# Factorization-machine kernel using Winograd block products with split-fp32r matmuls: closure binding in the product loop and the dependency list for the weight-square scaling

A Trainium2 kernel in Tile, reviewed for correctness before it was run.

## The reference

~~~python
import numpy as np
import jax
import jax.numpy as jnp
def _softmax(x, axis=-1):
    return jax.nn.softmax(x, axis=axis)
def _gelu(x):
    return jax.nn.gelu(x, approximate=True)
def _silu(x):
    return jax.nn.silu(x)
def _sigmoid(x):
    return jax.nn.sigmoid(x)
def _layernorm(x, axis=-1, eps=1e-5):
    m = jnp.mean(x, axis=axis, keepdims=True)
    v = jnp.var(x, axis=axis, keepdims=True)
    return (x - m) / jnp.sqrt(v + eps)
def _scatter_add(tgt, idx, src, axis=0):
    return tgt.at[idx].add(src)
def _segment_sum(src, seg, n):
    return jax.ops.segment_sum(src, seg, n)
kernel_name = 'mk_rec_standalone_d1_rec_572006'
def setup_inputs(seed: int = 0):
    np.random.seed(seed)
    _w = jnp.asarray
    def _rec_inputs():
        import jax
        import jax.numpy as jnp
        _rk = jax.random.key(seed)
        r_x = -0.000520686 + 1.00062 * jax.random.normal(jax.random.fold_in(_rk, 1), (1024, 512), jnp.float32)
        return r_x
    r_x = _rec_inputs()
    def _L0_rec_setup():
        import jax, jax.numpy as jnp
        import numpy as np
        FEATURE_SIZE = 512
        MODEL_SIZE = 512
        EMBEDDING_SIZE = 64
        BATCH = 4096
        key = jax.random.key(seed)
        k_x, k_w, k_lw, k_lb = jax.random.split(key, 4)
        x = jax.random.normal(k_x, (BATCH, FEATURE_SIZE), dtype=jnp.float32)
        weight = jax.random.uniform(k_w, (EMBEDDING_SIZE, FEATURE_SIZE, MODEL_SIZE), dtype=jnp.float32)
        bound = 1.0 / np.sqrt(FEATURE_SIZE)
        lin_w = jax.random.uniform(k_lw, (MODEL_SIZE, FEATURE_SIZE), dtype=jnp.float32, minval=-bound, maxval=bound)
        lin_b = jax.random.uniform(k_lb, (MODEL_SIZE,), dtype=jnp.float32, minval=-bound, maxval=bound)
        return {'x': x, 'weight': weight, 'lin_w': lin_w, 'lin_b': lin_b}
    _L0_rec_all = _L0_rec_setup()
    _L0_rec_in = {k: v for k, v in _L0_rec_all.items() if k in ('weight', 'lin_w', 'lin_b', )}
    del _L0_rec_all
    return {
        "r_x": r_x,
        "L0_rec_weight": _L0_rec_in["weight"],
        "L0_rec_lin_w": _L0_rec_in["lin_w"],
        "L0_rec_lin_b": _L0_rec_in["lin_b"],
    }
def reference(r_x, L0_rec_weight, L0_rec_lin_w, L0_rec_lin_b):
    import jax
    import jax.numpy as jnp
    def _L0_rec_ref(x, weight, lin_w, lin_b):
        import jax, jax.numpy as jnp
        import numpy as np
        FEATURE_SIZE = 512
        MODEL_SIZE = 512
        EMBEDDING_SIZE = 64
        BATCH = 4096
        out_lin = x @ lin_w.T + lin_b
        xv = jnp.einsum('bf,efm->bem', x, weight)
        zp = jnp.einsum('bf,efm->bem', jnp.square(x), jnp.square(weight))
        interaction = 0.5 * jnp.sum(jnp.square(xv) - zp, axis=1)
        return out_lin + interaction
    y = _L0_rec_ref(r_x, L0_rec_weight, L0_rec_lin_w, L0_rec_lin_b)
    return y
~~~

## The kernel before

This version read memory that it had not written, or went out of bounds:

~~~text
RuntimeError: Attempt to read data for psum tensor bank_6_119 (id: 7) accessed memory that's uninitialized
~~~

~~~python
import heapq
from collections import defaultdict
from contextlib import ExitStack
from types import SimpleNamespace
import concourse.bass as bass
import concourse.tile as tile
from concourse import mybir
from concourse.bass import ts
from concourse._compat import with_exitstack
F32 = mybir.dt.float32
F32R = mybir.dt.float32r
AF = mybir.ActivationFunctionType
ALU = mybir.AluOpType
AX = mybir.AxisListType
P = 128
U = 2.0 ** -12
S = 2.0 ** 12
TRIM = 1.0 - 2.0 ** -13
PLAIN = (1,)
LAG = 4
ORDER = (1, 6, 2, 3, 7, 5, 4)
SPLIT = dict.fromkeys(range(1, 8), "POOL")
RAW = {"w11": 2, "w12": 2, "w21": 2, "w22": 1, "T1": 1, "T2": 1}
PIECES, SQ, WSQ = 3, 2, 1
SMALL = {"p1": 4, "w": 4, "v": 2, "p5": 6}
PE, DVE, ACT, POOL, SP = "PE", "DVE", "ACT", "POOL", "SP"
NONE = ""
class Plan:
    HOP = 0.3
    OWN = 0.05
    AHEAD = 50.0
    def __init__(self):
        self.ops = []
        self.writer = {}
        self.readers = defaultdict(list)
    def add(self, costs, emit, reads=(), writes=(), key=None, land=0.0,
            move=0.0, both=False):
        op = SimpleNamespace(
            n=len(self.ops), costs=costs, emit=emit, key=key, land=land, move=move,
            deps=set(), succ=[], latest=None, end=None, both=both, engine=None,
        )
        for r in reads:
            if r in self.writer:
                op.deps.add(self.writer[r])
        for w in writes:
            op.deps.update(self.readers[w])
            if w in self.writer:
                op.deps.add(self.writer[w])
        for r in reads:
            self.readers[r].append(op.n)
        for w in writes:
            self.writer[w], self.readers[w] = op.n, []
        op.deps.discard(op.n)
        self.ops.append(op)
    def order(self):
        ops = self.ops
        chain = sorted((o for o in ops if o.key is not None), key=lambda o: o.key)
        t = 0.0
        for o in chain:
            o.latest = t
            t += o.costs[PE]
        for o in reversed(ops):
            for d in o.deps:
                ops[d].succ.append(o.n)
        waiting = [len(o.succ) for o in ops]
        stack = [o for o in ops if not o.succ]
        while stack:
            o = stack.pop()
            latest = t if o.latest is None else o.latest
            cost = min(o.costs.values()) + o.move + o.land + self.HOP
            for x in o.succ:
                latest = min(latest, ops[x].latest - cost)
            o.latest = latest
            for d in o.deps:
                waiting[d] -= 1
                if not waiting[d]:
                    stack.append(ops[d])
        left = [len(o.deps) for o in ops]
        pending = {e: set() for e in (NONE, PE, ACT, DVE, POOL, SP)}
        free = dict.fromkeys(pending, 0.0)
        running = dict.fromkeys(pending)
        times = [self.HOP]
        done, late, nxt, wire = [], 0.0, 0, 9.0
        def release(o):
            for e in o.costs:
                pending[e].add(o.n)
        def ready(o, e=None):
            at = self.HOP
            for d in o.deps:
                own = ops[d].engine == e and not ops[d].move
                at = max(
                    at, ops[d].end + (self.OWN * (e != PE) if own else self.HOP * (e != NONE))
                )
            return at
        def longer(e, by):
            free[e] += by
            running[e].end += by
            heapq.heappush(times, free[e])
            heapq.heappush(times, running[e].end + self.OWN)
            heapq.heappush(times, running[e].end + self.HOP)
        for o in ops:
            if not left[o.n]:
                release(o)
        def pick(e, now):
            if e == PE:
                if nxt < len(chain):
                    o = chain[nxt]
                    if not left[o.n] and ready(o, PE) <= now + 1e-6:
                        return o
                return None
            at = {n: ready(ops[n], e) for n in pending[e]}
            for n in sorted((n for n in at if at[n] <= now + 1e-6),
                            key=lambda n: (ops[n].latest, n)):
                o = ops[n]
                if e == SP and o.latest - self.AHEAD > now + 1e-6:
                    heapq.heappush(times, o.latest - self.AHEAD)
                    return None
                until = now + o.costs[e]
                if not any(
                    now + 1e-6 < at[u] < until - 0.2
                    and ops[u].latest < o.latest
                    and ops[u].latest + late < until + 0.1
                    for u in at
                ):
                    return o
            return None
        while len(done) < len(ops):
            now = heapq.heappop(times)
            moved = True
            while moved:
                moved = False
                for e in pending:
                    if free[e] > now + 1e-6:
                        continue
                    o = pick(e, now)
                    if o is None:
                        continue
                    moved = True
                    if e == PE:
                        nxt += 1
                        late = max(late, now - o.latest)
                    cost = o.costs[e]
                    if e == DVE and o.both and free[POOL] > now + 0.1:
                        over = free[POOL] - now
                        cost += 0.9 * over
                        longer(POOL, 0.35 * over)
                    elif e == POOL and free[DVE] > now + 0.1 and running[DVE].both:
                        over = free[DVE] - now
                        cost += 0.5 * over
                        longer(DVE, 0.9 * over)
                    free[e] = now + cost
                    running[e], o.engine = o, e
                    o.end = free[e] + o.land
                    if o.move:
                        wire = max(wire, free[e]) + o.move
                        o.end = wire + o.land
                    heapq.heappush(times, free[e])
                    heapq.heappush(times, o.end)
                    heapq.heappush(times, o.end + self.OWN)
                    heapq.heappush(times, o.end + self.HOP)
                    for f in o.costs:
                        pending[f].discard(o.n)
                    done.append((o, e))
                    for x in o.succ:
                        left[x] -= 1
                        if not left[x]:
                            release(ops[x])
        return done
@with_exitstack
def kernel_body(
    ctx: ExitStack,
    tc: tile.TileContext,
    xT: bass.AP,
    weight: bass.AP,
    lin_wT: bass.AP,
    lin_b: bass.AP,
    out: bass.AP,
):
    nc = tc.nc
    NG, NQ, _, NCB, KH, N = weight.shape
    B = xT.shape[1]
    M = out.shape[0]
    NB = B // P
    NK = 2 * KH
    MG = M // NG
    MI = MG // 4
    E = N // MI
    H = B // 2
    HM = M // 2
    NJ = H // P
    NH = NG * NCB
    sb = ctx.enter_context(tc.tile_pool(name="sb", bufs=1))
    dram = ctx.enter_context(
        tc.tile_pool(name="dram", bufs=1, space=bass.MemoryType.DRAM)
    )
    ps = ctx.enter_context(
        tc.tile_pool(name="ps", bufs=1, space=bass.MemoryType.PSUM)
    )
    ctx.enter_context(tc.manual_schedule())
    buf = {}
    def make(name, shape, dtype=F32, pool=sb):
        buf[name] = pool.tile(shape, dtype, tag=name, name=name)[:]
        return name
    def ring_of(names):
        state = [0]
        def take():
            state[0] += 1
            return names[(state[0] - 1) % len(names)]
        return take
    def ring(tag, n, shape, dtype=F32, pool=sb):
        return ring_of([make(f"{tag}_{i}", shape, dtype, pool) for i in range(n)])
    block = [P, KH, N]
    for i in range(1, 8):
        if i in PLAIN:
            make(f"X{i}", block)
        else:
            for z in "HLK":
                make(f"X{i}{z}", block, F32R)
    raw = {q: ring(q, n, block) for q, n in RAW.items()}
    piece = {z: ring(f"p{z}", PIECES, block, F32R) for z in "HLK"}
    square, wsquare = ring("sq", SQ, block), ring("wsq", WSQ, block)
    pairs = (sum(SMALL.values()) + 1) // 2
    small = []
    for i in range(pairs):
        make(f"s{i}", block)
        for k in range(2):
            buf[f"s{i}", k] = buf[f"s{i}"][:, k]
            small.append((f"s{i}", k))
    kept, at = {}, 0
    for n, size in SMALL.items():
        kept[n] = ring_of(small[at:at + size])
        at += size
    banks = ring("bank", 8, [P, N], F32, ps)
    acc_ring = ring("acc", 2, [P, NB, MG])
    make("turned", [P, NB, MG])
    bias = sb.tile([P, M // P], F32, tag="bias", name="bias")
    w2_sum = sb.tile([P, NK, M], F32, tag="w2_sum", name="w2_sum")
    acc_dram = dram.tile([P, M // P, B], F32, tag="accd", name="accd")
    lin_dram = dram.tile([P, M // P, B], F32, tag="lind", name="lind")
    plan = Plan()
    queues = {SP: nc.sync, ACT: nc.scalar}
    PASS = 0.2155
    WHOLE = 0.858
    def f32(n):
        return buf[n].bitcast(F32)
    def act(o, i, func, reads, writes, size=1024, scale=1.0, bias=0.0):
        def emit(_):
            nc.scalar.activation(o, i, func, bias=bias, scale=scale)
        plan.add({ACT: 0.1 + 0.94 * size / 1024}, emit, reads, writes)
    def stt(o, i, scalar, j, op, reads, writes, size=512, both=False, cost=None):
        def emit(_):
            nc.vector.scalar_tensor_tensor(o, i, scalar, j, ALU.mult, op)
        plan.add({DVE: cost or 0.1 + 1.1 * size / 1024}, emit, reads, writes, both=both)
    def dve(o, a, b, sub, reads, writes, size=512, both=False):
        def emit(_):
            (nc.vector.tensor_sub if sub else nc.vector.tensor_add)(o, a, b)
        plan.add({DVE: 0.1 + 1.1 * size / 1024}, emit, reads, writes, both=both)
    def pool(o, a, b, sub, reads, writes, size=1024):
        def emit(_):
            (nc.gpsimd.tensor_sub if sub else nc.gpsimd.tensor_add)(o, a, b)
        plan.add({POOL: 0.14 + 2.25 * size / 1024}, emit, reads, writes)
    def reduce(o, i, reads, writes):
        plan.add(
            {DVE: 1.18},
            lambda _: nc.vector.tensor_reduce(
                o, i.rearrange("p a (m e) -> p a m e", e=E), axis=AX.X, op=ALU.add
            ),
            reads, writes,
        )
    def dma(o, i, reads, writes, move=1.75, on=(SP,)):
        plan.add(dict.fromkeys(on, 0.45), lambda e: queues[e].dma_start(o, i), reads, writes,
                 land=2.0, move=move)
    def dma_add(o, i, reads, writes, move=2.75):
        plan.add(
            {POOL: 0.9}, lambda _: nc.gpsimd.dma_start(o, i, accum_op=ALU.add),
            tuple(reads) + tuple(writes), writes, land=2.5, move=move,
        )
    def used(*names):
        plan.add({NONE: 0.0}, None, (), names)
    x_src = xT.rearrange("(p k) b -> p k b", k=NK)
    lw_src = lin_wT.rearrange("(p k) m -> p k m", k=NK)
    spare = [f"{q}_{RAW[q] - 1}" for q in ("w11", "w12", "w21") if RAW[q] > 1]
    spare += [f"sq_{i}" for i in range(SQ)] + [f"s{i}" for i in reversed(range(pairs))]
    home = {}
    def place_at(n):
        home[n] = spare.pop(0) if n not in home else home[n]
        buf[n] = buf[home[n]]
        return n
    quads = {"A11": (0, 0), "A12": (0, 1), "A21": (1, 0), "A22": (1, 1)}
    OPERAND = {1: "A11", 2: "A12", 4: "A22", 5: "R5", 6: "R6", 7: "R7", 3: "R3"}
    for i, n in OPERAND.items():
        if i in PLAIN:
            home[n] = f"X{i}"
    for n in ("A22", "A12", "A21", "R5", "R6", "R7", "R3", "A11", "lw0", "lw1", "lt0", "lt1",
              "L11", "L22"):
        place_at(n)
    def landing(name, at):
        plan.add({SP: 0.0}, None, (), (name,), land=at - 2 * plan.HOP)
    def load_x(n, k, lo, hi, at):
        r, q = quads[n]
        half = H // 2
        nc.sync.dma_start(
            buf[n][:, k, lo * half:hi * half],
            x_src[:, q * KH + k, r * H + lo * half:r * H + hi * half],
        )
        for u in range(lo, hi):
            landing((n, k, u), at)
    def load_lw(queue, ks, c, at):
        n, k = f"lw{ks[0] // KH}", ks[0] % KH
        queue.dma_start(
            buf[n][:, k:k + len(ks), ts(c, HM)], lw_src[:, ks[0]:ks[0] + len(ks), ts(c, HM)]
        )
        for z in ks:
            landing((n, z % KH, c), at)
    load_x("A11", 0, 0, 1, 3.5)
    load_lw(nc.scalar, [0], 0, 3.5)
    load_x("A11", 0, 1, 2, 3.9)
    load_lw(nc.scalar, [1], 0, 5.2)
    load_x("A11", 1, 0, 2, 5.0)
    load_lw(nc.scalar, [2, 3], 0, 7.2)
    load_x("A12", 0, 0, 2, 6.4)
    load_x("A12", 1, 0, 2, 7.4)
    load_lw(nc.sync, [0, 1], 1, 8.4)
    load_lw(nc.sync, [2, 3], 1, 9.2)
    for at, (n, k) in enumerate((("A22", 0), ("A22", 1), ("A21", 0), ("A21", 1))):
        load_x(n, k, 0, 2, 10.0 + 0.8 * at)
    nc.scalar.dma_start(bias[:], lin_b)
    landing("bias", 9.5)
    nc.scalar.preload_act_table(AF.Square)
    def a_parts(*names):
        return tuple((n, k, u) for n in names if n in quads for k in range(KH) for u in range(2)) + tuple(
            n for n in names if n not in quads)
    def x_sum(o, a, b, kind, writes):
        reads = a_parts(a, b)
        if kind == "a - b":
            dve(buf[o], buf[a], buf[b], True, reads, writes, 1024, True)
        else:
            stt(buf[o], buf[a], -1.0, buf[b], ALU.subtract, reads, writes, 1024, True)
    lw = {(r, c): buf[f"lw{r}"][:, :, ts(c, HM)] for r in range(2) for c in range(2)}
    lw_names = {(r, c): tuple((f"lw{r}", k, c) for k in range(KH)) for r in range(2) for c in range(2)}
    lt = {
        k: buf[f"lt{(k - 1) // 2}"][:, (k - 1) % 2].rearrange("p (k m) -> p k m", k=KH)
        for k in range(1, 5)
    }
    def column_sums(q, t, needs, names, add):
        for k, x, y, r in (
            (1, q[0, 0], q[0, 1], needs[0, 0] + needs[0, 1]),
            (2, t[1], q[1, 1], names[1] + needs[1, 1]),
            (3, q[0, 1], q[1, 1], needs[0, 1] + needs[1, 1]),
            (4, q[1, 0], t[2], needs[1, 0] + names[2]),
        ):
            add(t[k], x, y, r, names[k])
    lt_names = {k: (("lt", k),) for k in range(1, 5)}
    x_sum("R5", "A22", "A21", "a - b", ("R5",))
    column_sums(lw, lt, lw_names, lt_names,
                lambda o, a, b, r, w: dve(o, a, b, False, r, w, 512, True))
    x_sum("R6", "R5", "A11", "-a - b", ("R6",))
    x_sum("R7", "A11", "A21", "a - b", ("R7",))
    x_sum("R3", "R6", "A12", "-a - b", ("R3",))
    for i in (5, 6, 2, 3, 7, 4):
        if i in PLAIN:
            continue
        n, (h, l, k) = OPERAND[i], (f"X{i}{z}" for z in "HLK")
        act(buf[h], buf[n], AF.Copy, a_parts(n), (h,), scale=S * TRIM)
        stt(buf[l], buf[n], S, f32(h), ALU.subtract, a_parts(n) + (h,), (l,), 1024, True)
        stt(buf[k], f32(h), -U, f32(l), ALU.add, (h, l), (k,), 1024, True)
    lhs = {i: (buf[n], a_parts(n)) for i, n in OPERAND.items()}
    def six():
        return [[banks() for _ in range(2)] for _ in range(3)]
    def one_level(p, rhs, left, bank, first, key, by_k=False):
        (b, b_names), (a, a_names) = rhs[p], left[p]
        steps = [(u, k) for k in range(KH) for u in range(2)] if by_k else [
            (u, k) for u in range(2) for k in range(KH)]
        if by_k:
            for at, (u, k) in enumerate(steps):
                for half in range(2):
                    def emit(_, u=u, k=k, half=half):
                        cols = slice(half * H // 2, (half + 1) * H // 2)
                        nc.tensor.matmul(
                            buf[bank[u]][:, cols], b[:, k, ts(u, P)], a[:, k, cols],
                            start=first and k == 0 and half == 0, stop=k == KH - 1,
                            skip_group_check=True,
                        )
                    names = (a_names[2 * k + half],) + (b_names[k],)
                    plan.add({PE: WHOLE / 2}, emit, names + (bank[u],), (bank[u],),
                             key=key + 0.1 * at + 0.05 * half)
            return
        for u in range(2):
            def emit(_, u=u):
                for k in range(KH):
                    nc.tensor.matmul(
                        buf[bank[u]], b[:, k, ts(u, P)], a[:, k, :], start=first and k == 0,
                        stop=k == KH - 1, skip_group_check=True,
                    )
            plan.add({PE: 2 * WHOLE}, emit, a_names + b_names + (bank[u],), (bank[u],),
                     key=key + 0.1 * u)
    def rhs_of(q, q_names, t, t_names):
        r = {p: (q[z], q_names[z]) for p, z in ((1, (0, 0)), (2, (1, 0)), (3, (1, 1)))}
        r.update({p: (t[k], t_names[k]) for p, k in ((5, 1), (6, 2), (7, 3), (4, 4))})
        return r
    f1, f2, f3 = six()
    zero = nc.const_aps.tensor(0.0, [P, N])
    for u in range(2):
        nc.tensor.matmul(
            buf[f2[u]], zero[:, 0:P], zero, start=True, stop=True, skip_group_check=True
        )
    plan.add({PE: 3.0}, None, (), tuple(f2), key=-2000)
    lin_rhs = rhs_of(lw, lw_names, lt, lt_names)
    def lin_copy(n, bank, c, sign):
        for u in range(2):
            act(buf[n][:, u], buf[bank[u]], AF.Identity, (bank[u], "bias"), ((n, u),), 512, sign,
                bias[:, 2 * c + u:2 * c + u + 1])
    def lin_minus(n, bank):
        for u in range(2):
            o = buf[n][:, u]
            dve(o, o, buf[bank[u]], True, ((n, u), bank[u]), ((n, u),))
    def lin_store(n, h, c):
        dma(lin_dram[:, ts(c, 2), ts(h, H)], buf[n], ((n, 0), (n, 1)), (("lind", h, c),))
    one_level(1, lin_rhs, lhs, f1, True, -1000, True)
    for u in range(2):
        act(buf[f2[u]], buf[f1[u]], AF.Copy, (f1[u],), (f2[u],), 512)
    one_level(2, lin_rhs, lhs, f1, False, -990, True)
    lin_copy("L11", f1, 0, 1.0)
    lin_store("L11", 0, 0)
    one_level(5, lin_rhs, lhs, f3, True, -980)
    lin_copy("L22", f3, 1, -1.0)
    one_level(6, lin_rhs, lhs, f2, False, -970)
    buf["L12"] = buf["lw0"]
    used(("L12", 0), ("L12", 1), *lw_names[0, 0], *lw_names[0, 1])
    lin_copy("L12", f2, 1, -1.0)
    one_level(3, lin_rhs, lhs, f3, False, -960)
    lin_minus("L12", f3)
    lin_store("L12", 0, 1)
    one_level(7, lin_rhs, lhs, f2, False, -950)
    lin_minus("L22", f2)
    lin_store("L22", 1, 1)
    one_level(4, lin_rhs, lhs, f2, False, -940)
    buf["L21"] = buf["A21"]
    used(("L21", 0), ("L21", 1), *a_parts("A21"))
    lin_copy("L21", f2, 0, 1.0)
    lin_store("L21", 1, 0)
    owners = defaultdict(list)
    for n, at in home.items():
        owners[at] += list(a_parts(n))
    for r in range(2):
        owners[home[f"lw{r}"]] += [*lw_names[r, 0], *lw_names[r, 1]]
        owners[home[f"lt{r}"]] += [("lt", 2 * r + 1), ("lt", 2 * r + 2)]
    for n, at in (("L11", "L11"), ("L22", "L22"), ("L12", "lw0"), ("L21", "A21")):
        owners[home[at]] += [(n, 0), (n, 1)]
    for at, names in owners.items():
        used(at, (at, 0), (at, 1), *names)
    QUAD = ("w11", "w12", "w21", "w22")
    RHS = {1: "w11", 2: "w21", 3: "w22", 4: "w21", 5: "T1", 6: "T2", 7: "w12"}
    now = {}
    def src(h, q):
        return weight[h // NCB, q][:, h % NCB]
    def load(h, n, q):
        now[h, n] = raw[n]()
        dma(buf[now[h, n]], src(h, q), (), (now[h, n],))
    def load_more(h, n, q):
        o = now[h, n]
        if isinstance(q, str):
            dma_add(buf[o], buf[now[h, q]], (now[h, q],), (o,))
        else:
            dma_add(buf[o], src(h, q), (), (o,))
    def w_squares(h, q):
        row, col = divmod(QUAD.index(q), 2)
        n, sq = now[h, q], wsquare()
        act(buf[sq], buf[n], AF.Square, (n,), (sq,))
        m = (h // NCB) * MG + (2 * col + h % NCB) * MI
        reduce(w2_sum[:, ts(row, KH), m:m + MI], buf[sq], (sq,), (("w2", row, m),))
    def split(n, by):
        h, l, k = (piece[z]() for z in "HLK")
        w = buf[n]
        act(buf[h], w, AF.Copy, (n,), (h,), scale=U * TRIM)
        if by == DVE:
            stt(buf[l], f32(h), -S, w, ALU.add, (n, h), (l,), 1024, True)
        else:
            act(buf[l], w, AF.Copy, (n,), (l,), scale=TRIM)
            pool(buf[l], w, f32(l), True, (n, l), (l,))
        pool(buf[k], f32(h), f32(l), True, (h, l), (k,))
        return h, l, k
    def prepare(h, p):
        if p == 5:
            for q in (0, 1, 3, 2):
                load(h, QUAD[q], q)
            load(h, "T1", 0)
            load_more(h, "T1", 1)
            w_squares(h, "w12")
        if p == 1:
            w_squares(h, "w11")
        if p == 6:
            load(h, "T2", 3)
            load_more(h, "T2", "T1")
            w_squares(h, "w22")
        if p == 2:
            w_squares(h, "w21")
        if p == 7:
            load_more(h, "w12", 3)
        if p == 4:
            load_more(h, "w21", "T2")
        n = now[h, RHS[p]]
        return n if p in PLAIN else split(n, SPLIT[p])
    acc_name = {}
    value = {}
    slot = [0]
    def finish(h, p, j, bank):
        row, col = {2: (0, 0), 3: (0, 1), 4: (1, 0), 7: (1, 1)}[p]
        g = h // NCB
        if j % 2 == 0:
            value["sq"] = square()
        sq = value["sq"]
        act(buf[sq][:, j % 2], buf[bank], AF.Square, (bank,), ((sq, j % 2),), 512)
        if j % 2:
            m, b = (2 * col + h % NCB) * MI, row * NJ + j - 1
            a = acc_name[g]
            reduce(buf[a][:, b:b + 2, m:m + MI], buf[sq], ((sq, 0), (sq, 1)), ((a, b // 2, m),))
    def product(h, p):
        ops = prepare(h, p)
        for j in range(NJ):
            at, bank = slot[0], banks()
            slot[0] += 1
            o, cols = buf[bank], ts(j, P)
            def mm(x, w, first):
                for k in range(KH):
                    nc.tensor.matmul(o, buf[x][:, k, cols], buf[w][:, k, :],
                                     start=first and k == 0, stop=k == KH - 1,
                                     skip_group_check=True)
            addend = {6: "p1", 2: "p1", 3: "w", 7: "w", 4: "v"}.get(p)
            addend = addend and value[addend, h, j]
            if p in PLAIN:
                plan.add({PE: 2 * WHOLE}, lambda _, mm=mm: mm(f"X{p}", ops, True),
                         (f"X{p}", ops), (bank,), key=at)
                if addend:
                    dve(o, o, buf[addend], False, (bank, addend), (bank,))
            else:
                def front(_, mm=mm):
                    mm(f"X{p}H", ops[0], True)
                    mm(f"X{p}L", ops[1], False)
                plan.add({PE: 4 * PASS}, front, (f"X{p}H", f"X{p}L", *ops[:2]), (bank,), key=at)
                if addend:
                    stt(o, o, 1 + U, buf[addend], ALU.add, (bank, addend), (bank,))
                else:
                    act(o, o, AF.Copy, (bank,), (bank,), 512, 1 + U)
                plan.add({PE: 2 * PASS}, lambda _, mm=mm: mm(f"X{p}K", ops[2], False),
                         (f"X{p}K", ops[2], bank), (bank,), key=at + LAG + 0.5)
            if p in (1, 5):
                n = value[f"p{p}", h, j] = kept[f"p{p}"]()
                act(buf[n], o, AF.Copy, (bank,), (n,), 512)
            if p == 6:
                n, p5 = kept["w"](), value["p5", h, j]
                value["w", h, j] = n
                dve(buf[n], o, buf[p5], False, (bank, p5), (n,))
            if p in (2, 3, 7, 4):
                finish(h, p, j, bank)
            if p == 7:
                n, p5 = kept["v"](), value["p5", h, j]
                value["v", h, j] = n
                dve(buf[n], o, buf[p5], True, (bank, p5), (n,))
    def turn(g):
        a, t = buf[acc_name[g]], buf["turned"]
        names = tuple(
            (acc_name[g], b, m) for b in range(NB // 2) for m in range(0, MG, MI)
        )
        plan.add({ACT: 0.45}, lambda _: nc.scalar.mul(a, a, 0.5), names, names)
        plan.add(
            {DVE: 0.37},
            lambda _: nc.vector.transpose(
                t.rearrange("p n m -> p (n m)"), a.rearrange("p n m -> p (n m)")
            ),
            names, ("turned",),
        )
        m, c = (g * MG) % P, g * MG // P
        rows = acc_dram[m:m + MG, c, :].rearrange("m (n q b) -> q m n b", q=P // MG, b=MG)
        for q in range(P // MG):
            dma(rows[q], buf["turned"][ts(q, MG)], ("turned",), (("accd", g, q),), 0.2)
    for g in range(NG):
        acc_name[g] = acc_ring()
    product(0, 5)
    for h in range(NH):
        for p in ORDER:
            if p != 5:
                product(h, p)
            elif h + 1 < NH:
                product(h + 1, p)
        if h % NCB == NCB - 1 and h + 1 < NH:
            turn(h // NCB)
    out_dst = out.rearrange("(c p) b -> p c b", p=P)
    sq_home = {"A11": "X1" if 1 in PLAIN else None}
    for n, q in (("A22", "w11"), ("A12", "w12"), ("A21", "w21")):
        sq_home[n] = raw[q]()
    for n, (r, q) in quads.items():
        o = sq_home[n]
        if n != "A11":
            dma(buf[o], x_src[:, ts(q, KH), ts(r, H)], (), (o,))
        act(buf[o], buf[o], AF.Square, (o,), (o,))
    for n, q in (("R5", "T1"), ("R6", "w22"), ("R3", "w12")):
        sq_home[n] = raw[q]()
    sq_home["R7"] = sq_home["A21"]
    for o, a, b, kind in (("R5", "A22", "A21", "a - b"), ("R6", "R5", "A11", "-a - b"),
                          ("R7", "A11", "A21", "a - b"), ("R3", "R6", "A12", "-a - b")):
        o, a, b = (sq_home[z] for z in (o, a, b))
        if kind == "a - b":
            dve(buf[o], buf[a], buf[b], True, (a, b), (o,), 1024, True)
        else:
            stt(buf[o], buf[a], -1.0, buf[b], ALU.subtract, (a, b), (o,), 1024, True)
    w2 = {(r, c): w2_sum[:, ts(r, KH), ts(c, HM)] for r in range(2) for c in range(2)}
    w2_names = {z: (("w2h", *z),) for z in w2}
    for (r, c), ap in w2.items():
        plan.add({ACT: 0.6}, lambda _, ap=ap: nc.scalar.mul(ap, ap, -0.5),
                 tuple(("w2", r, m) for m in range(M)
                       if ("w2", r, m) in plan.writer and m // MI % 4 // 2 == c), w2_names[r, c])
    wt_home = [raw[q]() for q in ("w11", "T2")]
    wt = {
        k: buf[wt_home[(k - 1) // 2]][:, (k - 1) % 2].rearrange("p (k m) -> p k m", k=KH)
        for k in range(1, 5)
    }
    wt_names = {k: (("wt", k),) for k in range(1, 5)}
    for z, n in enumerate(wt_home):
        used(n, ("wt", 2 * z + 1), ("wt", 2 * z + 2))
    column_sums(w2, wt, w2_names, wt_names,
                lambda o, a, b, r, w: pool(o, a, b, False, r, w, 512))
    left = {i: (buf[sq_home[n]], (sq_home[n],)) for i, n in OPERAND.items()}
    right = rhs_of(w2, w2_names, wt, wt_names)
    turn(NG - 1)
    o_name = {}
    for r, c in ((0, 0), (1, 0), (1, 1), (0, 1)):
        for u in range(2):
            n = o_name[r, c, u] = kept["p1" if r == c else "p5"]()
            ch = 2 * c + u
            dma(buf[n], lin_dram[:, ch, ts(r, H)], (("lind", r, c),), (n,), 1.0)
            dma_add(buf[n], acc_dram[:, ch, ts(r, H)],
                    tuple(("accd", g, q) for g in range(NG) for q in range(P // MG)
                          if g * MG // P == ch), (n,), 1.4)
    def into(r, c, bank, sub, done=False):
        for u in range(2):
            n = o_name[r, c, u]
            dve(buf[n], buf[n], buf[bank[u]], sub, (n, bank[u]), (n,))
            if done:
                dma(out_dst[:, 2 * c + u, ts(r, H)], buf[n], (n,), (), 1.0, (SP, ACT))
    f1, f2, f3 = six()
    key = slot[0] + 100
    one_level(1, right, left, f1, True, key)
    for u in range(2):
        act(buf[f2[u]], buf[f1[u]], AF.Copy, (f1[u],), (f2[u],), 512)
    one_level(2, right, left, f1, False, key + 1)
    into(0, 0, f1, False, True)
    one_level(5, right, left, f3, True, key + 2)
    into(1, 1, f3, True)
    one_level(6, right, left, f2, False, key + 3)
    into(0, 1, f2, True)
    one_level(3, right, left, f3, False, key + 4)
    into(0, 1, f3, True, True)
    one_level(7, right, left, f2, False, key + 5)
    into(1, 1, f2, True, True)
    one_level(4, right, left, f2, False, key + 6)
    into(1, 0, f2, False, True)
    for op, engine in plan.order():
        if op.emit:
            op.emit(engine)
def kernel(r_x, L0_rec_weight, L0_rec_lin_w, L0_rec_lin_b):
    import numpy as np
    import concourse.bacc as bacc
    from concourse.bass_utils import run_bass_kernel_spmd
    w = np.asarray(L0_rec_weight)
    n_e, n_f, n_m = w.shape
    p, n_k, width = 128, n_f // 128, 512
    m_in = width // n_e
    groups = n_m // (4 * m_in)
    w = w.reshape(n_e, p, 2, n_k // 2, groups, 2, 2, m_in).transpose(4, 2, 5, 1, 6, 3, 7, 0)
    arrays = {
        "xT": np.ascontiguousarray(np.asarray(r_x).T),
        "weight": np.ascontiguousarray(w).reshape(groups, 4, p, 2, n_k // 2, width),
        "lin_wT": np.ascontiguousarray(np.asarray(L0_rec_lin_w).T),
        "lin_b": np.ascontiguousarray(np.asarray(L0_rec_lin_b).reshape(-1, p).T),
    }
    nc = bacc.Bacc("TRN2", target_bir_lowering=False, num_devices=1)
    args = [
        nc.dram_tensor(n, a.shape, F32, kind="ExternalInput").ap()
        for n, a in arrays.items()
    ]
    shape = (arrays["lin_wT"].shape[1], arrays["xT"].shape[1])
    args.append(nc.dram_tensor("out", shape, F32, kind="ExternalOutput").ap())
    with tile.TileContext(nc) as tc:
        kernel_body(tc, *args)
    r = run_bass_kernel_spmd(nc, [arrays], core_ids=[0])
    return r.results[0]["out"].T
~~~

## The change

The kernel computes the linear layer plus the pairwise interaction with a seven-product Winograd scheme. Six of the seven products per weight block are done as three fp32r matmul passes that restore fp32 accuracy, and a planner orders the engine work added to it from named reads and writes. This revision binds the output bank and the batch columns of each trip to that trip's matmul helper, so that every deferred matmul writes its own PSUM bank. It also makes the scaling of each column half of `w2_sum` wait for exactly the reductions that fill that half.

~~~diff
--- before.py
+++ after.py
@@ -520,9 +520,9 @@
         for j in range(NJ):
             at, bank = slot[0], banks()
             slot[0] += 1
             o, cols = buf[bank], ts(j, P)
-            def mm(x, w, first):
+            def mm(x, w, first, o=o, cols=cols):
                 for k in range(KH):
                     nc.tensor.matmul(o, buf[x][:, k, cols], buf[w][:, k, :],
                                      start=first and k == 0, stop=k == KH - 1,
                                      skip_group_check=True)
@@ -608,9 +608,9 @@
     w2_names = {z: (("w2h", *z),) for z in w2}
     for (r, c), ap in w2.items():
         plan.add({ACT: 0.6}, lambda _, ap=ap: nc.scalar.mul(ap, ap, -0.5),
                  tuple(("w2", r, m) for m in range(M)
-                       if ("w2", r, m) in plan.writer and m // MI % 4 // 2 == c), w2_names[r, c])
+                       if ("w2", r, m) in plan.writer and m // HM == c), w2_names[r, c])
     wt_home = [raw[q]() for q in ("w11", "T2")]
     wt = {
         k: buf[wt_home[(k - 1) // 2]][:, (k - 1) % 2].rearrange("p (k m) -> p k m", k=KH)
         for k in range(1, 5)
~~~

## The check

The check is the build for the chip, then a run in the instruction-level simulator with its race detector on. The run must end, and the outputs must be finite and agree with the reference within bounds. The ways it can end:

A. it passes
B. a data race: two accesses to the same memory (SBUF, PSUM or DRAM) that nothing orders, a PSUM bank conflict among them
C. a semaphore race: a wait that different increments can meet, or an increment or clear that is not ordered with a wait and can change what the wait sees
D. deadlock or hang: instructions wait on each other for ever, whether the build finds the cycle, the simulator stops, or the run times out
E. NaN or inf turns up in an output or on the way
F. wrong values: finite, but they differ from the reference by more than the check allows
G. a read of memory that was never written or still holds another tile's data, or an access out of bounds
H. the build refuses the kernel: no space, an operand or instruction that the hardware rules do not allow, or a check of the builder such as low-precision accumulation
I. the chip stops the program with an error

## The review, before the run

The sizes are B=1024, M=512, N=512, NG=16, NCB=2, MG=32, MI=8, HM=256, NJ=4 and NH=32.

**The two edits.** `def mm(x, w, first, o=o, cols=cols)` freezes the bank and columns. Before, every deferred matmul of a product wrote the bank of j=3, so bank_6 (product 5, j=0) was read unwritten. The other captured names (`p`, `ops`) are constant per call of `product`. `w_squares` uses a global column `m = (h // NCB) * MG + ...`, and the scaled views are `ts(c, HM)`, so `m // HM == c` is the right set. Both edits are sound.

**PSUM.** `front` starts with `start=True` over the whole bank. ACT or DVE then rewrites it in place, and the K pass adds with `start=False`. Engine writes leave the written bits alone, as the Trainium skill's "PSUM — Partial Sum Buffer" says, so the add happens. The zero matmuls set f2's bits before the linear part, and at the end all banks have been written. The K pass at `at + LAG + 0.5` precedes the bank's reuse at `at + 8`. Safe.

**Split arithmetic.** XK = S·xl − xh and WK = U·wh − wl. Adding XK·WK to (1+U)(xh·wh + S·xl·wl) gives exactly (xh+xl)(wh+wl). Safe.

**Winograd signs.** c11 = p1+p2, −c12 = p1+p6+p5+p3, c21 = p1+p6+p7+p4, −c22 = p1+p6+p7+p5. The addends `p1`, `w`, `v` follow this, and squaring removes the signs. Safe as algebra.

**Startup aliases.** A22, A12 and A21 sit in the second raw buffers, and lw, lt, L11, L12 and L22 in the s blocks. `used(at, (at, 0), (at, 1), *names)` closes every alias before the products. Safe.

**Rings.**
- Raw: `w22`, `T1` and `T2` have one slot each and are last read before the next load is added. `w21` of h and of h+1 coexist in two slots. Safe.
- Pieces: three sets, with front and K spans that do not collide. Safe.
- `p1` and `w`: four slots for four values of j. Safe.
- `p5`: six slots. (h+1, j=2) replaces (h, 0) only after product 7 of h has read it. Safe.
- `v`: `SMALL` gives `"v": 2`, the names ("s4",0) and ("s4",1). In `product(h, 7)` every j takes `kept["v"]()`, so four values go into two slots: j=0 and j=2 share ("s4",0), j=1 and j=3 share ("s4",1). The readers come only in `product(h, 4)`, and `ORDER = (1, 6, 2, 3, 7, 5, 4)` places all of product 7, and product 5 of the next h, before it.

**Working the `v` ring out.** When v(h,2) is added, ("s4",0) has no reader yet for v(h,0), so only a write-after-write edge is recorded. Product 4 j=0 then reads `value["v", h, 0]`, whose last writer is v(h,2). It computes p4₀ + v₂, and j=1 computes p4₁ + v₃. Tile orders all these accesses as emitted and the bytes are written, so no race or uninitialised read is reported. The planner sees no cycle.

The damage is large. v = a21·w11 − a22·(w11+w12+w22) over 256 features each has a standard deviation near 27. Swapping two batch blocks adds an error near 38 to a c21 of standard deviation near 13, which is then squared and summed over 64 embeddings. Batches 512–767 and the columns with m % 32 < 16, one eighth of the output, are far off in every h.

**Tail.** `turn` waits for all 16 accumulator names of its group. The 32×32 transposes match the "(n q b)" store. The `lind` and `accd` names cover the reloads, and the eight output tiles are distinct. Safe.

**Build.** SBUF is about 203 KiB, and the earlier version with the same tiles reached the simulator.

The place that deserves the least trust is the two-slot `v` ring.

A 4%, B 1%, C 1%, D 1%, E 1%, F 88%, G 3%, H 1%, I 0%

Forecast: F

## The result

The version gave wrong values.

~~~text
output 0 (1024, 512): relative error 5.708e+00 (under 2e-2 is asked for); farthest at (579, 264): 503050.9375 for 7175.90966796875
~~~

## The repair

A later version passed the same check. Against the failing version:

~~~diff
--- before.py
+++ after.py
@@ -22,7 +22,7 @@
 SPLIT = dict.fromkeys(range(1, 8), "POOL")
 RAW = {"w11": 2, "w12": 2, "w21": 2, "w22": 1, "T1": 1, "T2": 1}
 PIECES, SQ, WSQ = 3, 2, 1
-SMALL = {"p1": 4, "w": 4, "v": 2, "p5": 6}
+SMALL = {"p1": 4, "w": 4, "v": 4, "p5": 6}
 PE, DVE, ACT, POOL, SP = "PE", "DVE", "ACT", "POOL", "SP"
 NONE = ""
 class Plan:
~~~

## Why

The fault is the entry `"v": 2` in `SMALL = {"p1": 4, "w": 4, "v": 2, "p5": 6}`. The `v` ring has half the slots its lifetime needs.

`NJ = H // P` is 512 / 128 = 4, so one call of `product(h, 7)` runs `n, p5 = kept["v"](), value["p5", h, j]` four times. The `small` slots are dealt out in order: s0 and s1 to `p1`, s2 and s3 to `w`, s4 to `v`, and s5 to s7 to `p5`. The `v` ring is therefore ("s4",0) and ("s4",1). Each h takes four, so j=0 and j=2 always get ("s4",0), and j=1 and j=3 get ("s4",1).

The only readers are in `product(h, 4)`, through `addend = addend and value[addend, h, j]`. `ORDER = (1, 6, 2, 3, 7, 5, 4)` places that call after all of product 7. The order is:

1. v(h,0) and v(h,1) are written.
2. v(h,2) and v(h,3) overwrite them.
3. Product 4 reads: j=0 adds v(h,2) and j=1 adds v(h,3). For j=2 and j=3 the addend is right.

`Plan.add` cannot object. It keys on buffer names, and when v(h,2) is added, nothing has yet been listed as a reader of v(h,0). For that slot it records only a write-after-write edge, and product 4 then depends on the last writer of the name. Every access is ordered and every byte is written, so only the comparison fails.

The reported place fits. Product 4 finishes into `(1, 0)`, that is row half 1 and `col` 0. With j=0 and j=1 wrong, the wrong batches are 512 to 767. With `m, b = (2 * col + h % NCB) * MI, row * NJ + j - 1`, where `m` counts inside each group of 32, the wrong columns are those with m % 32 below 16. Batch 579 is 512 + 67, so j=0; column 264 gives 264 % 32 = 8.

The size fits too (arithmetic, not run). The interaction is 0.5 times a sum over 64 embeddings of xv² − zp, and zp averages about 512 / 3 = 171. The value 503050.9 then asks for an xv of about 126 rms, against about 20 for 7175.9. The error v(h,2) − v(h,0) has a standard deviation near 38. The weights lie in [0, 1), so most of that error is shared by all 64 embeddings of a batch row and does not average out. A value near 126 is a plausible extreme over 256 rows.

The repair sets `"v": 4`. The ring then has one slot for each j, and all four values survive until product 4. In the next h, v(h+1,0) takes the slot of v(h,0) again, but by then `product(h, 4)` has been added, so its read is in `self.readers` and orders the overwrite. This is a cure; no check is loosened.

The repair has side effects that are not part of the cure. `pairs` goes from 8 to 9, one more [P, KH, N] fp32 tile of 4 KiB per partition; `p5` moves to later slots; and some startup homes shift, because `spare` is built from `pairs`.

The two edits of the change under review stay in the passing version. The `o=o, cols=cols` binding and `m // HM == c` did not cause this failure: `"v": 2` was already in the version before them, which stopped at an unwritten read first.

The evidence does not show the pattern of wrong elements beyond the one printed. That the error stays in one eighth of the output follows from the code and was not run.

## On a chip

It would do the same harm on a chip: the instructions, in the order their dependencies force, overwrite two of the four `v` values before they are read, and wrong finite numbers come out with no error. This rests on the code; no run on a chip is shown.

## The review in hindsight

The forecast and the cause were both right. The deciding step was to count each ring against the distance between its write and its read, and not merely to check that its accesses were ordered: "In `product(h, 7)` every j takes `kept["v"]()`, so four values go into two slots".

The next step explained why no checker would speak first: "When v(h,2) is added, ("s4",0) has no reader yet for v(h,0), so only a write-after-write edge is recorded." That separated wrong values from a race or a read of unwritten memory.

The predicted region, batches 512–767 and columns with m % 32 < 16, contains the reported element (579, 264). Clearing the two edits was also right, since the passing version keeps both.

## What to carry to other kernels

When buffers come from a round-robin ring, count the values taken from one value's write, that value included, up to its last read in the order in which the code adds them, and compare that count with the ring's size. A dependency tracker keyed on buffer names cannot replace this count: if the overwrite is recorded before the reader, it orders everything neatly and the reader gets the newer value. After a fix for an earlier crash, check the parts that the crash kept from ever being compared with the reference.
